# A change to a kernel

A Trainium2 kernel in raw Bass. Each change is traced through the code before it is run; then its result is given, and at the end why.

## The inputs

From the reference program:

~~~python
kernel_name = 'mk_flamingo_gated_d1_seqx_r8_c1f298'
~~~

The reference program's inputs, by name, type and shape:

~~~text
x: float32 [32, 64, 256]
ctx_2048: float32 [32, 64, 256]
g_xattn: float32 [1]
g_ffn: float32 [1]
L0_xattn_Wq: float32 [256, 256]
L0_xattn_bq: float32 [256]
L0_xattn_Wkv: float32 [256, 512]
L0_xattn_bkv: float32 [512]
L0_xattn_Wp: float32 [256, 256]
L0_xattn_bp: float32 [256]
L0_ffn_router_weight: float32 [8, 256]
L0_ffn_gate_up_proj: float32 [8, 352, 256]
L0_ffn_down_proj: float32 [8, 256, 176]
L0_ffn_sh_gate_w: float32 [704, 256]
L0_ffn_sh_up_w: float32 [704, 256]
L0_ffn_sh_down_w: float32 [256, 704]
L0_ffn_shared_gate_w: float32 [1, 256]
~~~

## The kernel

This version passes the check below. Parts that the changes do not touch are left out, as marked.

~~~python
import concourse.bass as bass
from concourse import mybir
from contextlib import ExitStack
import math
F32 = mybir.dt.float32
BF16 = mybir.dt.bfloat16
F16 = mybir.dt.float16
U16 = mybir.dt.uint16
U8 = mybir.dt.uint8
U32 = mybir.dt.uint32
ALU = mybir.AluOpType
ACT = mybir.ActivationFunctionType
AX = mybir.AxisListType
P = 128
TOKENS = 2048
TILES = TOKENS // P
C = 256
CH = C // P
HEADS = 16
HD = C // HEADS
PAIRS = HEADS // 2
HALF = TOKENS // 2
KT = TOKENS // P
KTH = KT // 2
QUARTERS = TOKENS // 512
XPARTS = 4
UNITS = TILES * HEADS
EXPERTS = 8
I_MOE = 176
I_SH = 704
FEATS = EXPERTS * I_MOE + I_SH
CHUNK = 2 * I_MOE
CHUNKS = FEATS // CHUNK
BLOCKS = -(-FEATS // P)
LAST_BLOCK = FEATS - (BLOCKS - 1) * P
GROUPS = [(g, min(g + 4, BLOCKS)) for g in range(0, BLOCKS, 4)]
ROUND = 1.5 * 2.0 ** 23
MARK = 0x6400
LN_EPS = 1e-5
Q_SCALE = 1.0 / math.sqrt(HD)
LN255 = math.log(255.0)
DVE_A, POOL_A = 6, 4
DVE_FRONT = 12
def build(nc, x, ctx_in, g_xattn, g_ffn, w_q, b_q, w_kv, b_kv, b_v_cols, w_p, b_p, w_route, w_gate, w_up, w_down, out):
    stack = ExitStack()
    with stack:
        def sb(name, shape, dt):
            return stack.enter_context(nc.sbuf_tensor(name, shape, dt))
        def pb(name, shape, dt=F32):
            return stack.enter_context(nc.psum_tensor(name, shape, dt))
        def sem(name):
            return stack.enter_context(nc.semaphore(name))
        x_all = sb("x_all", [P, TILES, C], F32)
        k_cols = sb("k_cols", [P, PAIRS, TOKENS], BF16)
        q_cols = sb("q_cols", [P, HEADS, TOKENS], BF16)
        v_rows = sb("v_rows", [P, KT, C], BF16)
        o_all = sb("o_all", [P, TILES, C], F32)
        s_all = sb("s_all", [P, TILES, 2 * HEADS], F32)
# ... lines 59 to 61 left out
        gu_w = sb("gu_w", [P, CH, 2, FEATS], F32)
        d_w = k_cols[:, :, :].rearrange("p j n -> p (j n)").bitcast(F32)[:, 0:BLOCKS * C].rearrange(
            "p (b n) -> p b n", b=BLOCKS)
        w_qk = sb("w_qk", [P, CH, 2 * C], F32)
        w_v = sb("w_v", [P, CH, C], F32)
        w_o = sb("w_o", [P, CH, C], F32)
        w_r = sb("w_r", [P, CH, EXPERTS + 1], F32)
        b_qk = sb("b_qk", [P, 2 * C], F32)
        b_v = sb("b_v", [P, CH], F32)
        b_o = sb("b_o", [P, C], F32)
        gates = sb("gates", [P, 2], F32)
        tgates = sb("tgates", [P, 2], F32)
        half_tgf = sb("half_tgf", [P, 1], F32)
# ... lines 75 to 79 left out
        def carver(area):
            at = [0]
            def carve(n):
                at[0] += n
                return area[:, at[0] - n:at[0]]
            return carve
# ... lines 86 to 95 left out
        v_ints = carve(TOKENS).bitcast(BF16).rearrange("p (m n) -> p m n", m=CH)
# ... lines 97 to 100 left out
        v_amax_t = carve(CH * TILES).rearrange("p (t m) -> p t m", t=TILES)
        amax = carve(2 * HEADS)
        r_step = carve(2 * HEADS)
        v_ch = o_all[:, :, :].rearrange("p t c -> p (t c)").rearrange("p (m n) -> p m n", m=CH)
        v_amax = sb("v_amax", [P, CH], F32)
        v_step = sb("v_step", [P, CH], F32)
        v_rstep = sb("v_rstep", [P, CH], F32)
        o_scale = sb("o_scale", [P, CH], F32)
        E = [sb(f"E{i}", [P, TOKENS], U16) for i in range(2)]
        PT = [sb(f"PT{i}", [P, HALF], BF16) for i in range(4)]
# ... lines 111 to 138 left out
        r_sum = sb("r_sum", [P, TILES * HEADS], F32)
        rinv = sb("rinv", [P, TILES, HEADS], F32)
        X = [pb(f"X{i}", [P, HALF]) for i in range(2)]
        M = [pb(f"M{i}", [P, 512]) for i in range(2)]
        TB = pb("TB", [P, 512])
        OB = pb("OB", [P, 512])
        TB16 = TB[:, :].bitcast(F16)
        s_ctx = [sem(f"ctx_loaded{u}") for u in range(2)]
        s_x = [sem(f"x_loaded{i}") for i in range(XPARTS)]
        s_w = sem("weights_loaded")
        s_ffw = sem("ffn_weights_loaded")
        s_id = sem("identities_made")
        s_pad = sem("pads_cleared")
        s_mark = sem("marks_set")
        s_zero = sem("other_heads_cleared")
        s_tg = sem("gate_tanh_done")
        s_wp = sem("weights_prepared")
        s_held = sem("waits_held")
        s_dve = sem("dve_chain")
        s_pool = sem("pool_chain")
        s_stat = sem("moments_done")
        s_rstd = sem("rstd_done")
        s_xn = sem("x_normalised")
# ... lines 162 to 165 left out
        s_vev = sem("v_read")
        s_qp = sem("q_pad_filled")
        s_ki = sem("k_ints_made")
        s_kp = sem("k_pad_filled")
        s_qt = sem("q_turned")
        s_kt = sem("k_turned")
        s_qe = sem("q_cols_stored")
        s_ke = sem("k_cols_stored")
        s_vi = sem("v_ints_made")
        s_vt = sem("v_turned")
        s_vr = sem("v_rows_stored")
        s_ms = sem("max_scores_made")
        s_mr = sem("max_scores_reduced")
        s_nm = sem("row_max_ready")
        s_xs = sem("exp_scores_made")
        s_bi = sem("bias_ready")
        s_ex = sem("exp_done")
        s_tu = sem("ints_turned")
        s_ea = sem("first_half_stored")
        s_eb = sem("second_half_stored")
# ... lines 186 to 204 left out
        s_gu = sem("gate_up_made")
        s_th = sem("tanh_done")
        s_ga = sem("gate_read")
        s_h = sem("h_chunk_done")
        s_ht = sem("h_turned")
        s_hc = sem("h_cols_copied")
        s_dn = sem("down_done")
        s_fi = sem("final_done")
        s_out = sem("stored")
        N_W = 11
        N_FFW = 5
        N_PAD = 5
        def wait(eng, s, n):
            if isinstance(n, int) and n <= 0:
                return
            eng.wait_ge(s, n)
        def hold(eng):
            eng.sem_inc(s_held, 1)
        def after(t, s, k):
            return (t, s + k) if s + k < HEADS else (t + 1, s + k - HEADS)
        class Chain:
            def __init__(self, eng, s):
                self.eng, self.s, self.base, self.k = eng, s, 0, 0
            def at(self, base):
                self.base, self.k = base, 0
            def inc(self, ins):
                self.k += 1
                ins.then_inc(self.s, 1)
            def step(self, ins, held=False):
                self.inc(ins)
                self.eng.wait_ge(self.s, self.base + self.k)
                if held:
                    hold(self.eng)
        block = stack.enter_context(nc.Block())
        @block.sync
        def _(sp):
            def load(dst, src):
                sp.dma_start(dst, src).then_inc(s_w, 16)
            def tile_in(n, u):
                wait(sp, s_xt, n - 1)
                sp.dma_start(ctx_tile[u], ctx_in[n]).then_inc(s_ctx[u], 16)
            for i in range(XPARTS):
                part = slice(i * TILES // XPARTS, (i + 1) * TILES // XPARTS)
                sp.dma_start(x_all[:, part, :], x[part].rearrange("t p c -> p t c")).then_inc(s_x[i], 16)
                if i == 0:
                    tile_in(0, 0)
                    tile_in(1, 1)
            load(w_qk[:, :, 0:C], w_q.rearrange("(m p) n -> p m n", p=P))
            load(w_qk[:, :, C:2 * C], w_kv.rearrange("(m p) n -> p m n", p=P)[:, :, 0:C])
            load(w_v[:, :, :], w_kv.rearrange("(m p) n -> p m n", p=P)[:, :, C:2 * C])
            load(b_qk[:, 0:C], b_q.partition_broadcast(P))
            load(b_qk[:, C:2 * C], b_kv[0:C].partition_broadcast(P))
            load(b_v[:, :], b_v_cols)
            load(w_o[:, :, :], w_p.rearrange("(m p) n -> p m n", p=P))
            load(b_o[:, :], b_p.partition_broadcast(P))
            load(w_r[:, :, :], w_route.rearrange("(m p) n -> p m n", p=P))
            load(gates[:, 0:1], g_xattn.partition_broadcast(P))
            load(gates[:, 1:2], g_ffn.partition_broadcast(P))
            sp.wait_ge(s_pad, N_PAD)
            for e in range(2):
                rows = slice(64 * (1 - e), 64 * (1 - e) + 64)
                for a in range(2):
                    sp.dma_start(q_cols[rows, e:HEADS:2, 1024 * a:1024 * (a + 1)],
                                 PT[0][rows, :].unsqueeze(1).broadcast_to([64, HEADS // 2, 1024])
                                 ).then_inc(s_zero, 16)
            with sp.Fori(1, TILES // 2) as i:
                for u in range(2):
                    tile_in(2 * i + u, u)
            sp.wait_ge(s_vr, 4)
            for m in range(CH):
                sp.dma_start(gu_w[:, m, 0, :], w_gate[m]).then_inc(s_ffw, 16)
                sp.dma_start(gu_w[:, m, 1, :], w_up[m]).then_inc(s_ffw, 16)
            sp.wait_ge(s_xs, 2 * HEADS * TILES)
            sp.dma_start(d_w[:, :, :], w_down.rearrange("(b p) n -> p b n", p=P)).then_inc(s_ffw, 16)
            with sp.Fori(0, TILES) as n:
                sp.wait_ge(s_fi, n + 1)
                sp.dma_start(out[n], x_all[:, n, :]).then_inc(s_out, 16)
            sp.wait_ge(s_out, 16 * TILES)
        @block.gpsimd
        def _(pool):
            chain = Chain(pool, s_pool)
            for ident in (id_f, id_h, id_b):
                chain.step(pool.memset(ident[:, :], 0.0))
                pool.affine_select(out=ident[:, :], in_=ident[:, :], compare_op=ALU.not_equal, fill=1.0, base=0,
                                   pattern=[[-1, P]], channel_multiplier=1).then_inc(s_id, 1)
            pool.memset(expo[:, :], -0.5).then_inc(s_id, 1)
            pool.iota(lanes[:, :], pattern=[[1, EXPERTS]], base=0, channel_multiplier=0,
                      allow_small_or_imprecise_dtypes=True).then_inc(s_id, 1)
            for u in range(2):
                pool.memset(q_pad[u], 0.0).then_inc(s_pad, 1)
            for u in range(2):
                pool.memset(k_pad[u], 0.0).then_inc(s_pad, 1)
            pool.memset(PT[0][:, :], 0.0).then_inc(s_pad, 1)
            pool.wait_ge(s_pad, N_PAD)
            pool.wait_ge(s_id, 5)
            for i in range(XPARTS):
                part = slice(i * TILES // XPARTS, (i + 1) * TILES // XPARTS)
                pool.wait_ge(s_stat, i + 1)
                chain.step(pool.tensor_scalar(vpe[:, part], mv[:, part, 1], LN_EPS, None, ALU.add))
                pool.tensor_tensor(rstd[:, part, 0], vpe[:, part], expo[:, part], ALU.pow).then_inc(s_rstd, 1)
            hat = k_hat.rearrange("p (h d) -> p h d", h=HEADS)
            rest = k_rest.rearrange("p (h d) -> p h d", h=HEADS)
            def split_k(n, u):
                chain.at(3 + XPARTS + POOL_A * n)
                pool.wait_ge(s_ki, n + 1)
                chain.step(pool.tensor_tensor(
                    hat, k_int[u].rearrange("p (h d) -> p h d", h=HEADS),
                    s_all[:, n, HEADS:2 * HEADS].unsqueeze(2).broadcast_to([P, HEADS, HD]), ALU.mult))
                wait(pool, s_kt, n - 1)
                hold(pool)
                chain.step(pool.tensor_copy(k_pad[u][:, :, 0, :], hat))
                chain.step(pool.tensor_tensor(rest, hat, k_pad[u][:, :, 0, :], ALU.subtract), held=True)
                chain.step(pool.tensor_copy(k_pad[u][:, :, 1, :], rest))
                pool.tensor_tensor(k_pad[u][:, :, 2, :], rest, k_pad[u][:, :, 1, :], ALU.subtract).then_inc(s_kp, 1)
                assert chain.k == POOL_A
            split_k(0, 0)
            split_k(1, 1)
            with pool.Fori(1, TILES // 2) as i:
                for u in range(2):
                    split_k(2 * i + u, u)
            end_a = 3 + XPARTS + POOL_A * TILES
            def front(n):
                wait(pool, s_x1, n)
                pool.tensor_tensor(x_bias, x_all[:, n, :], b_o[:, :], ALU.add).then_inc(s_xb, 1)
                pool.wait_ge(s_st2, n + 1)
                hold(pool)
                chain.at(end_a + n)
                chain.step(pool.tensor_scalar(vpe2, mv2[:, 1:2], LN_EPS, None, ALU.add))
                pool.tensor_tensor(rstd2, vpe2, expo[:, 0:1], ALU.pow).then_inc(s_rs2, 1)
            pool.wait_ge(s_wp, 3)
            pool.wait_ge(s_xs, 2 * HEADS * TILES)
            front(0)
            with pool.Fori(1, TILES) as n:
                front(n)
        @block.scalar
        def _(act):
            act.wait_ge(s_w, 16 * N_W)
            act.activation(tgates[:, :], gates[:, :], ACT.Tanh).then_inc(s_tg, 1)
            def copy_turned(n, u):
                act.wait_ge(s_xt, n + 1)
                wait(act, s_qkv, n - 1)
                act.activation(turned[u], X[0][:, 512 * u:512 * u + 512], ACT.Copy).then_inc(s_tc, 1)
            def store_v(n, u):
                act.wait_ge(s_qkv, n + 1)
                for m in range(CH):
                    last = act.activation(v_ch[:, m, bass.ts(n, P)], M[u][:, bass.ts(m, P)],
                                          ACT.Identity, bias=b_v[:, m:m + 1])
                last.then_inc(s_vev, 1)
            def store_q(n):
                act.wait_ge(s_qt, n + 1)
                for e in range(2):
                    rows = slice(64 * e, 64 * e + 64)
                    last = act.activation(q_cols[rows, e:HEADS:2, bass.ts(n, P)],
                                          TB[:, :].bitcast(BF16)[rows, :].rearrange("p (j n) -> p j n", j=PAIRS),
                                          ACT.Copy)
                last.then_inc(s_qe, 1)
            def stage_a(n, u, more=True):
                if more:
                    copy_turned(n + 1, 1 - u)
                store_v(n, u)
                if not isinstance(n, int) or n >= 2:
                    store_q(n - 2)
            copy_turned(0, 0)
            stage_a(0, 0)
            stage_a(1, 1)
            with act.Fori(1, TILES // 2 - 1) as i:
                for u in range(2):
                    stage_a(2 * i + u, u)
            stage_a(TILES - 2, 0)
            stage_a(TILES - 1, 1, False)
            store_q(TILES - 2)
            store_q(TILES - 1)
            def exp_half(t, s, half):
                U = HEADS * t + s
                j = 2 * s + half
                act.wait_ge(s_xs, 2 * U + half + 1)
                if half == 0:
                    act.wait_ge(s_bi, U + 1)
                    wait(act, s_tu, 2 * U - 2)
                act.activation(E[s % 2][:, :].bitcast(U8)[:, 2 * HALF * half:2 * HALF * (half + 1):2], X[half][:, :],
                               ACT.Exp, bias=bias[:, s % 4:s % 4 + 1], scale=s_all[:, t, s:s + 1],
                               accum_out=acc_all[:, t, j:j + 1]).then_inc(s_ex, 1)
            def store_second(t, s):
                U = HEADS * t + s
                act.wait_ge(s_tu, 2 * U + 2)
                wait(act, s_pv, 2 * U - 2)
                act.activation(PT[2 + s % 2][:, :], TB16, ACT.Copy, bias=-1024.0).then_inc(s_eb, 1)
            def attend(t, last):
                for s in range(HEADS):
                    exp_half(t, s, 1)
                    if s + 1 < HEADS or not last:
                        exp_half(*after(t, s, 1), 0)
                    store_second(t, s)
            act.wait_ge(s_mark, 2)
            exp_half(0, 0, 0)
            attend(0, False)
            with act.Fori(1, TILES - 1) as t:
                attend(t, False)
            attend(TILES - 1, True)
            def copy_att(n):
                act.wait_ge(s_at, n + 1)
                act.activation(att_t, TB[:, 0:C], ACT.Copy).then_inc(s_ac, 1)
            def copy_xn2(n):
                act.wait_ge(s_x2t, n + 1)
                wait(act, s_gu, CHUNKS * n)
                act.activation(xn2_t, TB[:, C:2 * C], ACT.Copy).then_inc(s_x2c, 1)
            def route(n):
                act.wait_ge(s_gap, n + 1)
                act.activation(e_gap, gap, ACT.Exp)
                act.activation(th_sh, logits[:, EXPERTS:EXPERTS + 1], ACT.Tanh, scale=0.5).then_inc(s_eg, 1)
            def tanh_chunk(n, c):
                act.wait_ge(s_gu, CHUNKS * n + c + 1)
                wait(act, s_ga, CHUNKS * n + c - 1)
                act.activation(th[c % 2], X[0][:, 512 * (c % 2):512 * (c % 2) + CHUNK], ACT.Tanh,
                               scale=0.5).then_inc(s_th, 1)
            def copy_h(n, g):
                a, b = GROUPS[g]
                rows = LAST_BLOCK if b - a == 1 else P
                act.wait_ge(s_ht, len(GROUPS) * n + g + 1)
                wait(act, s_dn, n)
                act.activation(h_cols[0:rows, a:b, :],
                               M[g % 2][0:rows, 0:P * (b - a)].rearrange(
                                   "p (b n) -> p b n", b=b - a), ACT.Copy).then_inc(s_hc, 1)
            def ffn(n, front):
                tanh_chunk(n, 0)
# ... lines 430 to 447 left out
            route(0)
            ffn(0, True)
            with act.Fori(1, TILES - 1) as n:
                ffn(n, True)
            ffn(TILES - 1, False)
        @block.vector
        def _(dve):
            chain = Chain(dve, s_dve)
            for i in range(2):
                dve.memset(E[i][:, :], MARK).then_inc(s_mark, 1)
            dve.wait_ge(s_w, 16 * N_W)
            dve.tensor_scalar(w_qk[:, :, 0:C], w_qk[:, :, 0:C], Q_SCALE, None, ALU.mult).then_inc(s_wp, 1)
            chain.step(dve.tensor_scalar(b_qk[:, 0:C], b_qk[:, 0:C], Q_SCALE, None, ALU.mult))
            dve.wait_ge(s_tg, 1)
            dve.tensor_scalar(b_o[:, :], b_o[:, :], tgates[:, 0:1], None, ALU.mult).then_inc(s_wp, 1)
            chain.step(dve.tensor_scalar(half_tgf[:, :], tgates[:, 1:2], 0.5, None, ALU.mult))
            BASE_A = 2
            for i in range(XPARTS):
                dve.wait_ge(s_x[i], 16)
                for n in range(i * TILES // XPARTS, (i + 1) * TILES // XPARTS):
                    chain.inc(dve.bn_stats(stats[:, n, :], x_all[:, n, :]))
                dve.wait_ge(s_dve, BASE_A + n + 1)
                for n in range(i * TILES // XPARTS, (i + 1) * TILES // XPARTS):
                    last = dve.bn_aggr(mv[:, n, :], stats[:, n, :])
                last.then_inc(s_stat, 1)
            BASE_A += TILES
            dve.wait_ge(s_stat, XPARTS)
            def normalise(n, u, part=XPARTS - 1):
                dve.wait_ge(s_rstd, part + 1)
                wait(dve, s_xt, n - 1)
                dve.tensor_scalar(xn[u], x_all[:, n, :], mv[:, n, 0:1], rstd[:, n, :], ALU.subtract,
                                  ALU.mult).then_inc(s_xn, 1)
            def quantise(n, u):
                wait(dve, s_qp, n)
                dve.wait_ge(s_qkv, n + 1)
                dve.tensor_tensor(qk, X[1][:, 512 * u:512 * u + 512], b_qk[:, :], ALU.add).then_inc(s_qkb, 1)
                dve.wait_ge(s_qkb, n + 1)
                heads = qk.rearrange("p (h d) -> p h d", h=2 * HEADS)
                chain.step(dve.tensor_reduce(amax, heads, axis=AX.X, op=ALU.max,
                                             apply_absolute_value=True))
                chain.step(dve.tensor_scalar(s_all[:, n, :], amax, 1.0 / 127.0, 1e-8, ALU.mult, ALU.max))
                chain.inc(dve.tensor_scalar(nsq_all[:, n, :], s_all[:, n, 0:HEADS], -1.0, None, ALU.mult))
                chain.step(dve.reciprocal(r_step, s_all[:, n, :]))
                chain.step(dve.tensor_tensor(heads, heads, r_step.unsqueeze(2).broadcast_to(
                    [P, 2 * HEADS, HD]), ALU.mult))
                wait(dve, s_kp, n - 1)
                dve.tensor_scalar(k_int[u], qk[:, C:2 * C], ROUND, -ROUND, ALU.add, ALU.add).then_inc(s_ki, 1)
                wait(dve, s_qt, n - 1)
                dve.tensor_scalar(
                    q_pad[u][:, :, 0:3, :],
                    qk[:, 0:C].rearrange("p (h d) -> p h d", h=HEADS).unsqueeze(2).broadcast_to([P, HEADS, 3, HD]),
                    ROUND, -ROUND, ALU.add, ALU.add).then_inc(s_qp, 1)
            def store_k(n):
                dve.wait_ge(s_kt, n + 1)
                dve.tensor_copy(k_cols[:, :, bass.ts(n, P)], OB[:, :].bitcast(BF16).rearrange(
                    "p (j n) -> p j n", j=PAIRS)).then_inc(s_ke, 1)
            def v_maxima(n):
                dve.wait_ge(s_vev, n + 1)
                chain.inc(dve.tensor_reduce(v_amax_t[:, n, :], v_ch[:, :, bass.ts(n, P)], axis=AX.X, op=ALU.max,
                                            apply_absolute_value=True))
            def stage_a(n, u, more=True):
                chain.at(BASE_A + DVE_A * n)
                if more:
                    normalise(n + 2, u)
                quantise(n, u)
                v_maxima(n)
                assert chain.k == DVE_A
                if not isinstance(n, int) or n >= 2:
                    store_k(n - 2)
            normalise(0, 0, 0)
            normalise(1, 1, 0)
            stage_a(0, 0)
            stage_a(1, 1)
            with dve.Fori(1, TILES // 2 - 1) as i:
                for u in range(2):
                    stage_a(2 * i + u, u)
            stage_a(TILES - 2, 0, False)
            stage_a(TILES - 1, 1, False)
            store_k(TILES - 2)
            store_k(TILES - 1)
            def reduce_quarter(t, s, k):
                U = HEADS * t + s
                dve.wait_ge(s_ms, QUARTERS * U + k + 1)
                dve.tensor_reduce(mx[:, s % 4, k:k + 1], M[k % 2][:, :], axis=AX.X, op=ALU.max).then_inc(s_mr, 1)
            def row_max(t, s):
                U = HEADS * t + s
                dve.wait_ge(s_mr, QUARTERS * (U + 1))
                dve.tensor_reduce(nmax[:, s % 4:s % 4 + 1], mx[:, s % 4, :], axis=AX.X, op=ALU.max).then_inc(s_nm, 1)
            def make_bias(t, s):
                U = HEADS * t + s
                dve.wait_ge(s_nm, U + 1)
                dve.tensor_scalar(bias[:, s % 4:s % 4 + 1], nmax[:, s % 4:s % 4 + 1], nsq_all[:, t, s:s + 1],
                                  LN255, ALU.mult, ALU.add).then_inc(s_bi, 1)
            def store_first(t, s):
                U = HEADS * t + s
                dve.wait_ge(s_tu, 2 * U + 1)
                wait(dve, s_pv, 2 * U - 3)
                dve.tensor_scalar(PT[s % 2][:, :], TB16, -1024.0, None, ALU.add).then_inc(s_ea, 1)
            def copy_o(t):
                dve.wait_ge(s_pv, 2 * HEADS * (t + 1))
                dve.tensor_copy(o_all[:, t, :], OB[:, 0:C]).then_inc(s_oc, 1)
            def attend(t, first, last):
                for s in range(HEADS):
                    if s == 0 and not first:
                        copy_o(t - 1)
                    store_first(t, s)
                    for k in range(QUARTERS):
                        if s + 3 < HEADS or not last:
                            reduce_quarter(*after(t, s, 3), k)
                        if s + 2 < HEADS or not last:
                            if k == 0:
                                row_max(*after(t, s, 2))
                            if k == 1:
                                make_bias(*after(t, s, 2))
            for k in range(QUARTERS):
                reduce_quarter(0, 0, k)
            row_max(0, 0)
            make_bias(0, 0)
            for k in range(QUARTERS):
                reduce_quarter(0, 1, k)
            row_max(0, 1)
            make_bias(0, 1)
            chain.at(BASE_A + DVE_A * TILES)
            chain.step(dve.tensor_reduce(v_amax[:, :], v_amax_t.rearrange("p t m -> p m t"), axis=AX.X, op=ALU.max))
            chain.step(dve.tensor_scalar(v_step[:, :], v_amax[:, :], 1.0 / 127.0, 1e-8, ALU.mult, ALU.max))
            chain.step(dve.reciprocal(v_rstep[:, :], v_step[:, :]))
            for m in range(CH):
                chain.step(dve.tensor_scalar(v_ch[:, m, :], v_ch[:, m, :], v_rstep[:, m:m + 1], ROUND, ALU.mult,
                                             ALU.add))
                dve.tensor_scalar(v_ints[:, m, :], v_ch[:, m, :], -ROUND, None, ALU.add).then_inc(s_vi, 1)
            chain.step(dve.tensor_scalar(o_scale[:, :], v_step[:, :], tgates[:, 0:1], None, ALU.mult))
            for m in range(CH):
                last = dve.tensor_scalar(w_o[:, m, :], w_o[:, m, :], o_scale[:, m:m + 1], None, ALU.mult)
            last.then_inc(s_wp, 1)
            for k in range(4):
                bank = TB if k % 2 == 0 else OB
                dve.wait_ge(s_vt, k + 1)
                dve.tensor_copy(v_rows[:, 4 * k:4 * k + 4, :].rearrange("p a c -> p (a c)"),
                                bank[:, :].bitcast(BF16)).then_inc(s_vr, 1)
            for k in range(QUARTERS):
                reduce_quarter(0, 2, k)
            attend(0, True, False)
            with dve.Fori(1, TILES - 1) as t:
                attend(t, False, False)
            attend(TILES - 1, False, True)
            copy_o(TILES - 1)
            base_c = BASE_A + DVE_A * TILES + 6
            acc = acc_all[:, :, :].rearrange("p t (h e) -> p (t h) e", e=2)
            dve.wait_ge(s_ex, 2 * HEADS * TILES)
            chain.at(base_c)
            chain.step(dve.tensor_tensor(r_sum[:, :], acc[:, :, 0], acc[:, :, 1], ALU.add))
            dve.reciprocal(rinv[:, :, :].rearrange("p t h -> p (t h)"), r_sum[:, :]).then_inc(s_ri, 1)
            dve.wait_ge(s_ri, 1)
            dve.wait_ge(s_oc, TILES)
            base_c += 1
            def normalise_att(n):
                wait(dve, s_at, n)
                dve.tensor_tensor(att.rearrange("p (h d) -> p h d", h=HEADS),
                                  o_all[:, n, :].rearrange("p (h d) -> p h d", h=HEADS),
                                  rinv[:, n, :].unsqueeze(2).broadcast_to([P, HEADS, HD]),
                                  ALU.mult).then_inc(s_an, 1)
            def residual(n):
                dve.wait_ge(s_y, n + 1)
                dve.wait_ge(s_xb, n + 1)
                dve.tensor_tensor(x_all[:, n, :], OB[:, C:2 * C], x_bias, ALU.add).then_inc(s_x1, 1)
                dve.wait_ge(s_x1, n + 1)
                hold(dve)
                chain.step(dve.bn_stats(stats2, x_all[:, n, :]), held=True)
                dve.bn_aggr(mv2, stats2).then_inc(s_st2, 1)
            def normalise_x1(n):
                dve.wait_ge(s_st2, n + 1)
                dve.wait_ge(s_rs2, n + 1)
                wait(dve, s_x2t, n)
                dve.tensor_scalar(xn2, x_all[:, n, :], mv2[:, 0:1], rstd2, ALU.subtract, ALU.mult).then_inc(s_xn2, 1)
            def route(n):
                dve.wait_ge(s_lo, n + 1)
                dve.tensor_copy(logits, TB[:, 0:EXPERTS + 1]).then_inc(s_lc, 1)
                dve.wait_ge(s_lc, n + 1)
                hold(dve)
                chain.step(dve.max(top_v, logits[:, 0:EXPERTS]), held=True)
                chain.step(dve.max_index(top_i.bitcast(U32), top_v, logits[:, 0:EXPERTS]))
                chain.step(dve.tensor_copy(top_f, top_i.bitcast(U32)))
                dve.tensor_tensor(gap, top_v[:, 1:2], top_v[:, 0:1], ALU.subtract).then_inc(s_gap, 1)
                dve.wait_ge(s_eg, n + 1)
                chain.step(dve.tensor_scalar(den, e_gap, 1.0, None, ALU.add))
                chain.step(dve.reciprocal(share[:, 0:1], den))
                chain.step(dve.tensor_scalar(share[:, 1:2], e_gap, share[:, 0:1], None, ALU.mult))
                chain.step(dve.tensor_scalar(share, share, half_tgf[:, :], None, ALU.mult))
                for k in range(2):
                    chain.step(dve.tensor_scalar(pick[:, EXPERTS * k:EXPERTS * (k + 1)], lanes[:, :],
                                                 top_f[:, k:k + 1], share[:, k:k + 1], ALU.is_equal, ALU.mult))
                chain.step(dve.tensor_scalar(sig, th_sh, 0.5, 0.5, ALU.mult, ALU.add))
                chain.step(dve.tensor_tensor(comb_all[:, n, 0:EXPERTS], pick[:, 0:EXPERTS],
                                             pick[:, EXPERTS:2 * EXPERTS], ALU.add))
                dve.tensor_scalar(comb_all[:, n, EXPERTS:EXPERTS + 1], sig, half_tgf[:, :], None,
                                  ALU.mult).then_inc(s_co, 1)
            def chunk(n, c):
                G = X[0][:, 512 * (c % 2):512 * (c % 2) + CHUNK]
                Up = X[1][:, 512 * (c % 2):512 * (c % 2) + CHUNK]
                dve.wait_ge(s_th, CHUNKS * n + c + 1)
                dve.scalar_tensor_tensor(out=ga[c % 2], in0=th[c % 2], scalar=1.0, in1=G, op0=ALU.add,
                                         op1=ALU.mult).then_inc(s_ga, 1)
                dve.wait_ge(s_ga, CHUNKS * n + c + 1)
                if c == 0:
# ... lines 652 to 659 left out
            def final(n):
                dve.wait_ge(s_dn, n + 1)
                dve.tensor_tensor(x_all[:, n, :], x_all[:, n, :], OB[:, 0:C], ALU.add).then_inc(s_fi, 1)
            def ffn(n, front):
                chain.at(base_c + DVE_FRONT * (n + 1))
# ... lines 665 to 690 left out
        def _(pe):
            def turn_tile(n, u):
                pe.wait_ge(s_ctx[u], 16 * ((n - u) // 2 + 1) if isinstance(n, int) else 8 * (n - u) + 16)
                pe.wait_ge(s_xn, n + 1)
                wait(pe, s_tc, n - 1)
                for m in range(CH):
                    pe.transpose(X[0][:, 512 * u + P * m:512 * u + P * m + P], xn[u][:, bass.ts(m, P)], id_f[:, :])
                for m in range(CH):
                    last = pe.transpose(X[0][:, 512 * u + C + P * m:512 * u + C + P * m + P],
                                        ctx_tile[u][:, bass.ts(m, P)], id_f[:, :])
                last.then_inc(s_xt, 1)
# ... lines 702 to 731 left out
            def stage_a(n, u, more=True):
                if more:
                    turn_tile(n + 1, 1 - u)
                project(n, u)
                if not isinstance(n, int) or n >= 2:
                    turn_pads(n - 2, u)
            pe.wait_ge(s_id, 5)
            pe.wait_ge(s_pad, N_PAD)
            turn_tile(0, 0)
            pe.wait_ge(s_w, 16 * N_W)
            pe.wait_ge(s_wp, 1)
            stage_a(0, 0)
            stage_a(1, 1)
# ... lines 745 to 750 left out
            turn_pads(TILES - 1, 1)
            def max_scores(t, s, k):
                wait(pe, s_mr, QUARTERS * (HEADS * t + s) + k - 1)
                pe.matmul(M[k % 2][:, :], q_cols[:, s, bass.ts(t, P)], k_cols[:, s // 2, bass.ts(k, 512)],
                          start=True, stop=True).then_inc(s_ms, 1)
            def exp_scores(t, s, half):
                wait(pe, s_ex, 2 * (HEADS * t + s) + half - 1)
                for b in range(2):
                    last = pe.matmul(X[half][:, bass.ts(b, 512)], q_cols[:, s, bass.ts(t, P)],
                                     k_cols[:, s // 2, HALF * half + 512 * b:HALF * half + 512 * b + 512],
                                     start=True, stop=True)
                last.then_inc(s_xs, 1)
            def turn_ints(t, s, half):
                U = HEADS * t + s
                pe.wait_ge(s_ex, 2 * U + half + 1)
                if half == 0:
                    wait(pe, s_eb, U)
                else:
                    pe.wait_ge(s_ea, U + 1)
                for k in range(KTH):
                    kt = KTH * half + k
                    last = pe.transpose(TB16[:, bass.ts(k, P)], E[s % 2][:, :].bitcast(F16)[:, bass.ts(kt, P)],
                                        id_h[:, :])
                last.then_inc(s_tu, 1)
            def times_v(t, s, half):
                U = HEADS * t + s
# ... lines 777 to 788 left out
            def attend(t, first, last):
                for s in range(HEADS):
                    turn_ints(t, s, 0)
                    maxima = s + 3 < HEADS or not last
                    if maxima:
                        max_scores(*after(t, s, 3), 0)
                    if not (first and s == 0):
                        times_v(t if s else t - 1, (s - 1) % HEADS, 1)
                    if maxima:
                        max_scores(*after(t, s, 3), 1)
                    if s + 1 < HEADS or not last:
                        exp_scores(*after(t, s, 1), 1)
                    turn_ints(t, s, 1)
                    if maxima:
                        max_scores(*after(t, s, 3), 2)
                    times_v(t, s, 0)
                    if maxima:
                        max_scores(*after(t, s, 3), 3)
                    if s + 2 < HEADS or not last:
                        exp_scores(*after(t, s, 2), 0)
            pe.wait_ge(s_qe, TILES)
            pe.wait_ge(s_zero, 64)
            pe.wait_ge(s_ke, TILES)
            pe.wait_ge(s_qkb, TILES)
            pe.wait_ge(s_vev, TILES)
            for k in range(QUARTERS):
                max_scores(0, 0, k)
            for half in range(2):
                exp_scores(0, 0, half)
            for k in range(QUARTERS):
                max_scores(0, 1, k)
            exp_scores(0, 1, 0)
            for k in range(2):
                max_scores(0, 2, k)
            pe.wait_ge(s_vi, CH)
            for k in range(4):
                bank = TB if k % 2 == 0 else OB
                wait(pe, s_vr, k - 1)
                for i in range(4):
                    for m in range(CH):
                        last = pe.transpose(bank[:, :].bitcast(BF16)[:, C * i + P * m:C * i + P * m + P],
                                            v_ints[:, m, bass.ts(4 * k + i, P)], id_b[:, :])
                last.then_inc(s_vt, 1)
            pe.wait_ge(s_vr, 4)
            for k in range(2, QUARTERS):
                max_scores(0, 2, k)
            attend(0, True, False)
            with pe.Fori(1, TILES - 1) as t:
                attend(t, False, False)
            attend(TILES - 1, False, True)
            times_v(TILES - 1, HEADS - 1, 1)
            def turn_att(n):
                pe.wait_ge(s_an, n + 1)
                wait(pe, s_x2c, n)
                wait(pe, s_lc, n)
                for m in range(CH):
                    last = pe.transpose(TB[:, bass.ts(m, P)], att[:, bass.ts(m, P)], id_f[:, :])
                last.then_inc(s_at, 1)
            def project_att(n):
                pe.wait_ge(s_ac, n + 1)
                wait(pe, s_fi, n - 1)
                for m in range(CH):
                    last = pe.matmul(OB[:, C:2 * C], att_t[:, bass.ts(m, P)], w_o[:, m, :], start=(m == 0),
                                     stop=(m == CH - 1))
                last.then_inc(s_y, 1)
            def turn_xn2(n):
                pe.wait_ge(s_xn2, n + 1)
                for m in range(CH):
                    last = pe.transpose(TB[:, C + P * m:C + P * m + P], xn2[:, bass.ts(m, P)], id_f[:, :])
                last.then_inc(s_x2t, 1)
            def route(n):
                pe.wait_ge(s_x2c, n + 1)
                for m in range(CH):
                    last = pe.matmul(TB[:, 0:EXPERTS + 1], xn2_t[:, bass.ts(m, P)], w_r[:, m, :], start=(m == 0),
                                     stop=(m == CH - 1))
                last.then_inc(s_lo, 1)
            def gate_up(n, c):
                if c == 0:
                    pe.wait_ge(s_x2c, n + 1)
                wait(pe, s_ga, CHUNKS * n + c - 1)
                wait(pe, s_h, CHUNKS * n + c - 1)
                for side in range(2):
                    for m in range(CH):
                        last = pe.matmul(X[side][:, 512 * (c % 2):512 * (c % 2) + CHUNK],
                                         xn2_t[:, bass.ts(m, P)], gu_w[:, m, side, CHUNK * c:CHUNK * (c + 1)],
                                         start=(m == 0), stop=(m == CH - 1))
                last.then_inc(s_gu, 1)
            def turn_h(n, g):
                a, b = GROUPS[g]
                done = -(-min(P * b, FEATS) // CHUNK)
                pe.wait_ge(s_h, CHUNKS * n + done)
                wait(pe, s_hc, len(GROUPS) * n + (g - 1 if g >= 2 else 0))
                if b - a == 1:
                    hold(pe)
                for k in range(a, b):
                    w = min(P, FEATS - P * k)
                    last = pe.transpose(M[g % 2][0:w, P * (k - a):P * (k - a) + P],
                                        h_rows[:, P * k:P * k + w], id_f[:, :])
                last.then_inc(s_ht, 1)
            def down(n, g, front):
                pe.wait_ge(s_hc, len(GROUPS) * n + g + 1)
                if g == 0 and front:
                    pe.wait_ge(s_x1, n + 2)
                for k in range(*GROUPS[g]):
                    w = min(P, FEATS - P * k)
                    last = pe.matmul(OB[:, 0:C], h_cols[0:w, k, :], d_w[0:w, k, :], start=(k == 0),
                                     stop=(k == BLOCKS - 1))
                if g == len(GROUPS) - 1:
                    last.then_inc(s_dn, 1)
# ... lines 898 to 913 left out
                if front:
                    turn_xn2(n + 1)
                down(n, 2, front)
                turn_h(n, 3)
                turn_h(n, 4)
                if front:
                    route(n + 1)
                down(n, 3, front)
                down(n, 4, front)
            pe.wait_ge(s_wp, 3)
            pe.wait_ge(s_oc, TILES)
            turn_att(0)
            project_att(0)
            turn_xn2(0)
            route(0)
            pe.wait_ge(s_ffw, 16 * N_FFW)
            ffn(0, True)
            with pe.Fori(1, TILES - 1) as n:
                ffn(n, True)
            ffn(TILES - 1, False)
def kernel(**inputs):
# ... lines 935 to 962 left out
    for name, v in laid.items():
        arrays[f"in_{name}"] = np.ascontiguousarray(v)
        args.append(nc.dram_tensor(f"in_{name}", v.shape, mb.dt.from_np(v.dtype), kind="ExternalInput").ap())
    out = nc.dram_tensor("out_y", (TILES, P, C), mb.dt.float32, kind="ExternalOutput").ap()
# ... lines 967 to 970 left out
~~~

## The check

Each version is built for the chip and then run in the instruction-level simulator with its race detector on. The run must end, and the outputs must be finite and agree with the reference within bounds. A version can fail by a data race, a semaphore race, a deadlock, NaN or inf, wrong values, a read of memory that it has not written, or a refusal by the build. The simulator fills memory that was never written with NaN and refuses most reads of bytes that still belong to an earlier tile.

## Change 1, to the kernel above

~~~diff
--- before.py
+++ after.py
@@ -36,6 +36,7 @@
 GROUPS = [(g, min(g + 4, BLOCKS)) for g in range(0, BLOCKS, 4)]
 ROUND = 1.5 * 2.0 ** 23
 MARK = 0x6400
+MARKS = 2.0 ** 73 * (1 + MARK / 2.0 ** 23)
 LN_EPS = 1e-5
 Q_SCALE = 1.0 / math.sqrt(HD)
 LN255 = math.log(255.0)
@@ -145,7 +146,8 @@
         TB16 = TB[:, :].bitcast(F16)
         s_ctx = [sem(f"ctx_loaded{u}") for u in range(2)]
         s_x = [sem(f"x_loaded{i}") for i in range(XPARTS)]
-        s_w = sem("weights_loaded")
+        s_w = sem("qkv_weights_loaded")
+        s_wl = sem("later_weights_loaded")
         s_ffw = sem("ffn_weights_loaded")
         s_id = sem("identities_made")
         s_pad = sem("pads_cleared")
@@ -173,7 +175,8 @@
         s_ke = sem("k_cols_stored")
         s_vi = sem("v_ints_made")
         s_vt = sem("v_turned")
-        s_vr = sem("v_rows_stored")
+        s_vra = sem("v_rows_stored_by_scalar")
+        s_vrd = sem("v_rows_stored_by_vector")
         s_ms = sem("max_scores_made")
         s_mr = sem("max_scores_reduced")
         s_nm = sem("row_max_ready")
@@ -211,7 +214,8 @@
         s_dn = sem("down_done")
         s_fi = sem("final_done")
         s_out = sem("stored")
-        N_W = 11
+        N_W = 6
+        N_WL = 5
         N_FFW = 5
         N_PAD = 5
         def wait(eng, s, n):
@@ -238,28 +242,31 @@
         block = stack.enter_context(nc.Block())
         @block.sync
         def _(sp):
-            def load(dst, src):
-                sp.dma_start(dst, src).then_inc(s_w, 16)
+            def load(dst, src, done):
+                sp.dma_start(dst, src).then_inc(done, 16)
             def tile_in(n, u):
                 wait(sp, s_xt, n - 1)
                 sp.dma_start(ctx_tile[u], ctx_in[n]).then_inc(s_ctx[u], 16)
-            for i in range(XPARTS):
+            def load_x(i):
                 part = slice(i * TILES // XPARTS, (i + 1) * TILES // XPARTS)
                 sp.dma_start(x_all[:, part, :], x[part].rearrange("t p c -> p t c")).then_inc(s_x[i], 16)
-                if i == 0:
-                    tile_in(0, 0)
-                    tile_in(1, 1)
-            load(w_qk[:, :, 0:C], w_q.rearrange("(m p) n -> p m n", p=P))
-            load(w_qk[:, :, C:2 * C], w_kv.rearrange("(m p) n -> p m n", p=P)[:, :, 0:C])
-            load(w_v[:, :, :], w_kv.rearrange("(m p) n -> p m n", p=P)[:, :, C:2 * C])
-            load(b_qk[:, 0:C], b_q.partition_broadcast(P))
-            load(b_qk[:, C:2 * C], b_kv[0:C].partition_broadcast(P))
-            load(b_v[:, :], b_v_cols)
-            load(w_o[:, :, :], w_p.rearrange("(m p) n -> p m n", p=P))
-            load(b_o[:, :], b_p.partition_broadcast(P))
-            load(w_r[:, :, :], w_route.rearrange("(m p) n -> p m n", p=P))
-            load(gates[:, 0:1], g_xattn.partition_broadcast(P))
-            load(gates[:, 1:2], g_ffn.partition_broadcast(P))
+            load_x(0)
+            tile_in(0, 0)
+            load(w_qk[:, :, 0:C], w_q.rearrange("(m p) n -> p m n", p=P), s_w)
+            load(b_qk[:, 0:C], b_q.partition_broadcast(P), s_w)
+            load_x(1)
+            load(w_qk[:, :, C:2 * C], w_kv.rearrange("(m p) n -> p m n", p=P)[:, :, 0:C], s_w)
+            load(w_v[:, :, :], w_kv.rearrange("(m p) n -> p m n", p=P)[:, :, C:2 * C], s_w)
+            load(b_qk[:, C:2 * C], b_kv[0:C].partition_broadcast(P), s_w)
+            load(b_v[:, :], b_v_cols, s_w)
+            tile_in(1, 1)
+            load_x(2)
+            load_x(3)
+            load(gates[:, 0:1], g_xattn.partition_broadcast(P), s_wl)
+            load(gates[:, 1:2], g_ffn.partition_broadcast(P), s_wl)
+            load(b_o[:, :], b_p.partition_broadcast(P), s_wl)
+            load(w_o[:, :, :], w_p.rearrange("(m p) n -> p m n", p=P), s_wl)
+            load(w_r[:, :, :], w_route.rearrange("(m p) n -> p m n", p=P), s_wl)
             sp.wait_ge(s_pad, N_PAD)
             for e in range(2):
                 rows = slice(64 * (1 - e), 64 * (1 - e) + 64)
@@ -270,7 +277,8 @@
             with sp.Fori(1, TILES // 2) as i:
                 for u in range(2):
                     tile_in(2 * i + u, u)
-            sp.wait_ge(s_vr, 4)
+            sp.wait_ge(s_vra, 2)
+            sp.wait_ge(s_vrd, 2)
             for m in range(CH):
                 sp.dma_start(gu_w[:, m, 0, :], w_gate[m]).then_inc(s_ffw, 16)
                 sp.dma_start(gu_w[:, m, 1, :], w_up[m]).then_inc(s_ffw, 16)
@@ -331,15 +339,13 @@
                 chain.at(end_a + n)
                 chain.step(pool.tensor_scalar(vpe2, mv2[:, 1:2], LN_EPS, None, ALU.add))
                 pool.tensor_tensor(rstd2, vpe2, expo[:, 0:1], ALU.pow).then_inc(s_rs2, 1)
-            pool.wait_ge(s_wp, 3)
+            pool.wait_ge(s_wp, 4)
             pool.wait_ge(s_xs, 2 * HEADS * TILES)
             front(0)
             with pool.Fori(1, TILES) as n:
                 front(n)
         @block.scalar
         def _(act):
-            act.wait_ge(s_w, 16 * N_W)
-            act.activation(tgates[:, :], gates[:, :], ACT.Tanh).then_inc(s_tg, 1)
             def copy_turned(n, u):
                 act.wait_ge(s_xt, n + 1)
                 wait(act, s_qkv, n - 1)
@@ -365,7 +371,10 @@
                 if not isinstance(n, int) or n >= 2:
                     store_q(n - 2)
             copy_turned(0, 0)
+            act.wait_ge(s_w, 16 * N_W)
             stage_a(0, 0)
+            act.wait_ge(s_wl, 16 * N_WL)
+            act.activation(tgates[:, :], gates[:, :], ACT.Tanh).then_inc(s_tg, 1)
             stage_a(1, 1)
             with act.Fori(1, TILES // 2 - 1) as i:
                 for u in range(2):
@@ -395,8 +404,15 @@
                     if s + 1 < HEADS or not last:
                         exp_half(*after(t, s, 1), 0)
                     store_second(t, s)
+            def store_v_rows(i):
+                k = 2 * i
+                act.wait_ge(s_vt, k + 1)
+                act.activation(v_rows[:, 4 * k:4 * k + 4, :].rearrange("p a c -> p (a c)"),
+                               TB[:, :].bitcast(BF16), ACT.Copy).then_inc(s_vra, 1)
             act.wait_ge(s_mark, 2)
+            store_v_rows(0)
             exp_half(0, 0, 0)
+            store_v_rows(1)
             attend(0, False)
             with act.Fori(1, TILES - 1) as t:
                 attend(t, False)
@@ -454,24 +470,16 @@
         def _(dve):
             chain = Chain(dve, s_dve)
             for i in range(2):
-                dve.memset(E[i][:, :], MARK).then_inc(s_mark, 1)
-            dve.wait_ge(s_w, 16 * N_W)
-            dve.tensor_scalar(w_qk[:, :, 0:C], w_qk[:, :, 0:C], Q_SCALE, None, ALU.mult).then_inc(s_wp, 1)
-            chain.step(dve.tensor_scalar(b_qk[:, 0:C], b_qk[:, 0:C], Q_SCALE, None, ALU.mult))
-            dve.wait_ge(s_tg, 1)
-            dve.tensor_scalar(b_o[:, :], b_o[:, :], tgates[:, 0:1], None, ALU.mult).then_inc(s_wp, 1)
-            chain.step(dve.tensor_scalar(half_tgf[:, :], tgates[:, 1:2], 0.5, None, ALU.mult))
-            BASE_A = 2
-            for i in range(XPARTS):
+                dve.memset(E[i][:, :].bitcast(F32), MARKS).then_inc(s_mark, 1)
+            def statistics(i):
+                tiles = range(i * TILES // XPARTS, (i + 1) * TILES // XPARTS)
                 dve.wait_ge(s_x[i], 16)
-                for n in range(i * TILES // XPARTS, (i + 1) * TILES // XPARTS):
+                for n in tiles:
                     chain.inc(dve.bn_stats(stats[:, n, :], x_all[:, n, :]))
-                dve.wait_ge(s_dve, BASE_A + n + 1)
-                for n in range(i * TILES // XPARTS, (i + 1) * TILES // XPARTS):
+                dve.wait_ge(s_dve, chain.k)
+                for n in tiles:
                     last = dve.bn_aggr(mv[:, n, :], stats[:, n, :])
                 last.then_inc(s_stat, 1)
-            BASE_A += TILES
-            dve.wait_ge(s_stat, XPARTS)
             def normalise(n, u, part=XPARTS - 1):
                 dve.wait_ge(s_rstd, part + 1)
                 wait(dve, s_xt, n - 1)
@@ -514,8 +522,17 @@
                 assert chain.k == DVE_A
                 if not isinstance(n, int) or n >= 2:
                     store_k(n - 2)
+            statistics(0)
+            dve.wait_ge(s_w, 16 * N_W)
+            dve.tensor_scalar(w_qk[:, :, 0:C], w_qk[:, :, 0:C], Q_SCALE, None, ALU.mult).then_inc(s_wp, 1)
+            chain.step(dve.tensor_scalar(b_qk[:, 0:C], b_qk[:, 0:C], Q_SCALE, None, ALU.mult))
+            dve.wait_ge(s_stat, 1)
             normalise(0, 0, 0)
             normalise(1, 1, 0)
+            for i in range(1, XPARTS):
+                statistics(i)
+            dve.wait_ge(s_stat, XPARTS)
+            BASE_A = chain.k
             stage_a(0, 0)
             stage_a(1, 1)
             with dve.Fori(1, TILES // 2 - 1) as i:
@@ -523,8 +540,21 @@
                     stage_a(2 * i + u, u)
             stage_a(TILES - 2, 0, False)
             stage_a(TILES - 1, 1, False)
-            store_k(TILES - 2)
-            store_k(TILES - 1)
+            chain.at(BASE_A + DVE_A * TILES)
+            chain.step(dve.tensor_reduce(v_amax[:, :], v_amax_t.rearrange("p t m -> p m t"), axis=AX.X, op=ALU.max))
+            chain.step(dve.tensor_scalar(v_step[:, :], v_amax[:, :], 1.0 / 127.0, 1e-8, ALU.mult, ALU.max))
+            chain.step(dve.reciprocal(v_rstep[:, :], v_step[:, :]))
+            for m in range(CH):
+                chain.inc(dve.tensor_scalar(v_ch[:, m, :], v_ch[:, m, :], v_rstep[:, m:m + 1], ROUND, ALU.mult,
+                                            ALU.add))
+                store_k(TILES - CH + m)
+                dve.wait_ge(s_dve, chain.base + chain.k)
+                dve.tensor_scalar(v_ints[:, m, :], v_ch[:, m, :], -ROUND, None, ALU.add).then_inc(s_vi, 1)
+            def store_v(i):
+                k = 2 * i + 1
+                dve.wait_ge(s_vt, k + 1)
+                dve.tensor_copy(v_rows[:, 4 * k:4 * k + 4, :].rearrange("p a c -> p (a c)"),
+                                OB[:, :].bitcast(BF16)).then_inc(s_vrd, 1)
             def reduce_quarter(t, s, k):
                 U = HEADS * t + s
                 dve.wait_ge(s_ms, QUARTERS * U + k + 1)
@@ -565,33 +595,27 @@
             make_bias(0, 0)
             for k in range(QUARTERS):
                 reduce_quarter(0, 1, k)
+                if k == 1:
+                    store_v(0)
+                    store_v(1)
             row_max(0, 1)
             make_bias(0, 1)
-            chain.at(BASE_A + DVE_A * TILES)
-            chain.step(dve.tensor_reduce(v_amax[:, :], v_amax_t.rearrange("p t m -> p m t"), axis=AX.X, op=ALU.max))
-            chain.step(dve.tensor_scalar(v_step[:, :], v_amax[:, :], 1.0 / 127.0, 1e-8, ALU.mult, ALU.max))
-            chain.step(dve.reciprocal(v_rstep[:, :], v_step[:, :]))
-            for m in range(CH):
-                chain.step(dve.tensor_scalar(v_ch[:, m, :], v_ch[:, m, :], v_rstep[:, m:m + 1], ROUND, ALU.mult,
-                                             ALU.add))
-                dve.tensor_scalar(v_ints[:, m, :], v_ch[:, m, :], -ROUND, None, ALU.add).then_inc(s_vi, 1)
+            for k in range(QUARTERS):
+                reduce_quarter(0, 2, k)
+            dve.wait_ge(s_tg, 1)
+            dve.tensor_scalar(b_o[:, :], b_o[:, :], tgates[:, 0:1], None, ALU.mult).then_inc(s_wp, 1)
+            dve.tensor_scalar(half_tgf[:, :], tgates[:, 1:2], 0.5, None, ALU.mult).then_inc(s_wp, 1)
             chain.step(dve.tensor_scalar(o_scale[:, :], v_step[:, :], tgates[:, 0:1], None, ALU.mult))
             for m in range(CH):
                 last = dve.tensor_scalar(w_o[:, m, :], w_o[:, m, :], o_scale[:, m:m + 1], None, ALU.mult)
             last.then_inc(s_wp, 1)
-            for k in range(4):
-                bank = TB if k % 2 == 0 else OB
-                dve.wait_ge(s_vt, k + 1)
-                dve.tensor_copy(v_rows[:, 4 * k:4 * k + 4, :].rearrange("p a c -> p (a c)"),
-                                bank[:, :].bitcast(BF16)).then_inc(s_vr, 1)
-            for k in range(QUARTERS):
-                reduce_quarter(0, 2, k)
             attend(0, True, False)
             with dve.Fori(1, TILES - 1) as t:
                 attend(t, False, False)
             attend(TILES - 1, False, True)
             copy_o(TILES - 1)
             base_c = BASE_A + DVE_A * TILES + 6
+            dve.wait_ge(s_wp, 4)
             acc = acc_all[:, :, :].rearrange("p t (h e) -> p (t h) e", e=2)
             dve.wait_ge(s_ex, 2 * HEADS * TILES)
             chain.at(base_c)
@@ -815,23 +839,24 @@
                 max_scores(0, 0, k)
             for half in range(2):
                 exp_scores(0, 0, half)
-            for k in range(QUARTERS):
+            for k in range(2):
                 max_scores(0, 1, k)
-            exp_scores(0, 1, 0)
-            for k in range(2):
-                max_scores(0, 2, k)
             pe.wait_ge(s_vi, CH)
             for k in range(4):
                 bank = TB if k % 2 == 0 else OB
-                wait(pe, s_vr, k - 1)
+                wait(pe, s_vra if k % 2 == 0 else s_vrd, k // 2)
                 for i in range(4):
                     for m in range(CH):
                         last = pe.transpose(bank[:, :].bitcast(BF16)[:, C * i + P * m:C * i + P * m + P],
                                             v_ints[:, m, bass.ts(4 * k + i, P)], id_b[:, :])
                 last.then_inc(s_vt, 1)
-            pe.wait_ge(s_vr, 4)
             for k in range(2, QUARTERS):
+                max_scores(0, 1, k)
+            exp_scores(0, 1, 0)
+            for k in range(QUARTERS):
                 max_scores(0, 2, k)
+            pe.wait_ge(s_vra, 2)
+            pe.wait_ge(s_vrd, 2)
             attend(0, True, False)
             with pe.Fori(1, TILES - 1) as t:
                 attend(t, False, False)
@@ -920,7 +945,7 @@
                     route(n + 1)
                 down(n, 3, front)
                 down(n, 4, front)
-            pe.wait_ge(s_wp, 3)
+            pe.wait_ge(s_wp, 4)
             pe.wait_ge(s_oc, TILES)
             turn_att(0)
             project_att(0)
~~~

### Trace

1. Hunks in order.
 - `MARKS`: new fp32 constant.
 - `s_w` split into `s_w` and `s_wl`; `s_vr` into `s_vra` and `s_vrd`; `N_W = 6`, `N_WL = 5`.
 - Sync queue: loads reordered; `gu_w` waits on both new semaphores.
 - Pool and PE: `s_wp` target 3 becomes 4.
 - Scalar: Tanh moves after `stage_a(0, 0)`; `store_v_rows` reads TB.
 - Vector: E memset as F32; `statistics(i)`; `BASE_A = chain.k`; the v maxima, scaling and `v_ints` move directly after stage A; `store_v` reads OB; the gate scaling moves later; `wait_ge(s_wp, 4)` added.
 - PE: v transposes move between quarters 1 and 2 of `max_scores(0, 1, ·)`.

2. `MARKS`. 2^73 has biased exponent 200 = 0xC8, which shifted by 23 is 0x64000000. The mantissa field is 0x6400, so the word is 0x64006400, two U16 marks. E is 2048 U16 = 1024 F32 per partition. The bytes are those of the old memset, and `act.wait_ge(s_mark, 2)` still precedes Exp. Closed.

3. Load counts. On `s_w`: w_q, b_q, w_k, w_v, b_kv, b_v, six. On `s_wl`: two gates, b_o, w_o, w_r, five. `store_v` in Scalar reads `b_v` after its `s_w` wait, and PE and Vector wait for `16 * N_W` too. `gates` is read after `s_wl` reaches 80. Vector's `b_o` and `w_o` scaling follows `dve.wait_ge(s_tg, 1)`, which follows `s_wl`. PE reads `w_r` after `s_wp` 4, downstream of the same event. Every moved load has a wait before its reader.

4. Does the front of Vector deadlock? `statistics(0)` brings `chain.k` to 4 and waits for 4. `b_qk` makes 5. Parts 1 to 3 wait for 9, 13 and 17. `BASE_A` is 17 rather than 18, because `half_tgf` now counts on `s_wp`. Pool needs `s_stat` 1 for `rstd` part 0, which `normalise(0, 0, 0)` awaits; that increment is already issued. `dve.wait_ge(s_stat, 1)` orders `mv`. No cycle is found.

5. `s_wp`: w_qk 1, b_o 2, half_tgf 3, w_o 4, all from Vector. PE's early target 1 is met by w_qk. Pool and PE want 4, and Vector's own wait for 4 orders `half_tgf` before `route`. Sound.

6. V handover. PE k=0 writes TB after `s_qe` 16; k=1 writes OB after `s_ke` 16. k=2 waits for `s_vra` 1, k=3 for `s_vrd` 1. Scalar's `store_v_rows(0)` waits for `s_vt` 1, needing nothing from Exp. `exp_half(0, 0, 0)` needs `s_xs` 1 and `s_bi` 1, both available before the transposes must finish. `store_v_rows(1)` waits for `s_vt` 3. Vector's `store_v(0)` and `store_v(1)` wait for 2 and 4. PE's quarters 0 and 1 of unit 1 precede the transposes and Vector reduces them before `store_v`. `exp_scores(0, 1, 0)` waits for `s_ex` 1, given by that first Exp. TB and OB are different banks, and attention starts only after `s_vra` 2 and `s_vrd` 2. The chain terminates and no bank is shared at once. Scalar may read PSUM and write BF16 to SBUF.

7. Moved reads in Vector. Who writes `v_amax_t`, and is every write finished before the moved reduction? The writer is `chain.inc(dve.tensor_reduce(v_amax_t[:, n, :], ...))`, which increments `s_dve` without waiting. It is the sixth of `DVE_A = 6`, so tile n's write makes count 17 + 6(n+1). Tile 0's write makes 23; the first `chain.step` of tile 1 waits for 24, covering it. Tile 7's makes 65 and tile 8 waits for 66. Tile 14's makes 107 and tile 15 waits for 108. Tile 15's makes 113, and no further tile follows.

8. What follows tile 15? `stage_a(TILES - 1, 1, False)` ends with `store_k(13)`: `dve.wait_ge(s_kt, 14)`, a copy from OB to `k_cols`, increment of `s_ke`. Next come `chain.at(113)` and `chain.step(dve.tensor_reduce(v_amax[:, :], v_amax_t...))`. The `step` waits for 114 only after issuing the read. No wait for 113 lies before it.

9. Does `s_kt` 14 carry the order? It comes from PE's `turn_pads(13, ...)`, in PE's stage 15; the body is left out. It runs in PE order after `project(15)`, while the write for tile 15 is made after Vector's `quantise(15)`. No printed PE wait at that place takes a Vector event later than that write; `s_ke` 16 is awaited later. Moreover, nothing Vector has signalled between the write and `store_k(13)` exists for PE to have observed: the only signal after the write, before the read, is that copy's own `s_ke`, and Vector waits for nothing after it.

10. How was it closed before? The old code ran `store_k(14)`, `store_k(15)`, then `reduce_quarter(0, 0, ·)`. Those wait for `s_ms`, which PE gives after `pe.wait_ge(s_ke, TILES)`, whose last three increments come from Vector instructions behind the tile-15 write. That round trip ordered the write before the reduction. The change moved the reduction ahead of it, and the round trip no longer lies between.

11. Does queue order suffice? The Trainium skill's VectorE page says the DRAIN does not make a same-engine read-after-write safe, and that a semaphore is what the compiler uses; it measures one intervening op as removing the stale read on silicon. Here one copy intervenes, so the chip value might be right. The check, however, looks for ordering. The kernel itself waits for own increments across intervening Vector ops: `wait(dve, s_qp, n)` before overwriting `qk`, `s_mr` before `row_max`, and, in this change, `dve.wait_ge(s_dve, chain.base + chain.k)` although `store_k` stands between `v_ch` and `v_ints`. The tile-15 column of `v_amax_t` has no such wait.

12. Remaining places. The overwrite of `v_ch` comes after the 114 to 116 waits, so tile 15's reading of it is finished. The `v_ints` read awaits 117, then 118. `o_scale` is 119, six counts past 113, agreeing with `base_c`. `copy_o` overwrites `v_ch` bytes well after PE consumed `v_ints`. The aliasing of the carved area is partly left out and not judged.

13. Weighing: counts, banks and handovers close. One access does not: the final reduction reads `v_amax_t[:, 15, :]` without an ordering wait after its write. It is missing on every schedule and is met before attention. The expected result is a reported data race on Vector; the doubt is whether the detector accepts the intervening instruction as order.

Verdict before the run: it fails with a data race (chance of passing: 17 in 100).

### Result

The version failed with a data race.

~~~text
RaceCondition: Single-core race (core 0)
READ(gu_w) without proper synchronization with prior op WRITE(gu_w) which is DVE instruction #209, but this READ is only synchronized with DVE instructions through #206.
Prior Instruction I-1749 : DVE TensorReduce wait:S[v_read]>=16 out=[dt.float32@gu_w_set+7870:[[8448, 128], [1, 2]]] in=[dt.float32@o_all_set+1920:[[4096, 128], [2048, 2], [1, 128]]] op=AluOpType.max axis=AxisListType.X apply_absolute_value=True  update:S[dve_chain]++1
Current Instruction I-1752 : DVE TensorReduce out=[dt.float32@v_amax_set:[[2, 128], [1, 2]]] in=[dt.float32@gu_w_set+7840:[[8448, 128], [1, 2], [2, 16]]] op=AluOpType.max axis=AxisListType.X  update:S[dve_chain]++1
~~~

## Trying a fix

Steps 7 to 10 found it: #209, I-1749, is the tile-15 write of `v_amax_t` (`gu_w_set+7870`), making `s_dve` 113. I-1752, the moved reduction into `v_amax`, is synchronized only through #206. A wait for 113 must precede it.

~~~diff
--- before.py
+++ after.py
@@ -542,4 +542,5 @@
             stage_a(TILES - 1, 1, False)
             chain.at(BASE_A + DVE_A * TILES)
+            dve.wait_ge(s_dve, chain.base)
             chain.step(dve.tensor_reduce(v_amax[:, :], v_amax_t.rearrange("p t m -> p m t"), axis=AX.X, op=ALU.max))
             chain.step(dve.tensor_scalar(v_step[:, :], v_amax[:, :], 1.0 / 127.0, 1e-8, ALU.mult, ALU.max))
~~~

`chain.base` is 17 + 6 * 16 = 113, exactly the count made by the last `v_maxima`, so the wait covers every column of `v_amax_t`. It adds no increment: the later steps still reach 119, which is `base_c`. The awaited instructions are already issued on Vector, so no deadlock can come of it. The remaining risk is a second race hidden behind this one, in the new V handover or in the carved area whose lines are partly left out. Chance of passing: 87 in 100.

The patched version passed the check.

The run confirms that the wait for 113 orders the tile-15 write before the moved reduction, and that no second fault shows in the simulator; the patched version was not run on a chip. The patch cures the fault. The wait covers every Vector instruction up to the tile-15 write, and the only instruction that it newly holds back is the moved reduction, since the `step` that issues the reduction already waits for 114 right after it. `store_k(13)` still lies between write and wait, and the change's other moves stay. The single run proves no hunk by itself.

## Why change 1 failed

The rule, taken from the message: the detector requires a Vector read to be synchronised with the earlier Vector write, and queue order does not count, even with a copy in between.

Before the change, `reduce_quarter(0, 0, ·)` stood between. Its `s_ms` wait comes from PE after `pe.wait_ge(s_ke, TILES)`, whose last three counts are given by Vector copies behind the write. `row_max(0, 0)` then waited for `s_mr` 4, given by Vector reductions later still, so that wait covered the write too.

On a chip (not run), the VectorE page says that one intervening Vector op removed the stale read in its measurements. The copy in `store_k(13)` is such an op, so likely only the checker objects.

The trace in hindsight. The forecast was right, and step 8 decided it. Steps 4, 7 and 12 hold when recounted: 17 from 4 + 1 + 12, tile 15's write at 17 + 96 = 113, and `o_scale` at 119, equal to `base_c`. Step 9 rested partly on the left-out body of `turn_pads`; the message bears out its conclusion. The doubt left open in steps 11 and 13, whether the detector takes the copy in between as order, is settled: it does not. The patched version's pass fits steps 2 to 6 and 12 for the checker.

To carry over. When a reduction over per-tile results is moved up to just after the loop that makes them, check that a wait which covers the last tile's write, by its own increment or by that of a later compute instruction, or an explicit drain, stands before the read: waits that later tiles supply for earlier ones are missing there, and a round trip through another engine may have been what ordered it.
